# A change to a kernel

A Trainium2 kernel in raw Bass for eight cores. Each change is traced through the code before it is run; then its result is given, and at the end why.

## The inputs

From the reference program:

~~~python
kernel_name = 'mk_rec_standalone_d1_rec_r8_054f4d'
~~~

The reference program's inputs, by name, type and shape, before any split over the cores:

~~~text
r_sequence_ids: int32 [1024, 200]
r_retrieved_indices: int32 [1024, 50]
L0_rec_item_embeddings: float32 [12500, 512]
L0_rec_W_rec: float32 [512, 512]
L0_rec_b_rec: float32 [512]
L0_rec_gate_W: float32 [512, 1024]
L0_rec_gate_b: float32 [512]
L0_rec_proj_W: float32 [12500, 512]
L0_rec_proj_b: float32 [12500]
~~~

## The kernel

This version passes the check below.

~~~python
from contextlib import ExitStack
import concourse.bass as bass
from concourse import mybir
ACT = mybir.ActivationFunctionType
ALU = mybir.AluOpType
F32 = mybir.dt.float32
F32R = mybir.dt.float32r
BF16 = mybir.dt.bfloat16
I32 = mybir.dt.int32
U16 = mybir.dt.uint16
U8 = mybir.dt.uint8
FP8 = mybir.dt.float8e5
P = 128
CORES = 8
BATCH, SEQ, TOPK, ITEMS, HID = 1024, 200, 50, 12500, 512
ROWS = BATCH // CORES
KT = HID // P
HI = -(-(ITEMS + 1) // P)
TILE_HIST, TILE_RETR = SEQ // 2, TOPK // 2
TILE_IDS = TILE_HIST + TILE_RETR
LO_WORDS, HI_WORDS = P // 2, HI // 2
RETR_WEIGHT = 256
FP8_ONE, FP8_RETR_WEIGHT = 0x3C, 0x5C
NO_ITEM = 63 << 8
SIDE, DUP = 4, 4
GROUP_ROWS = 4 * [24] + [16, 8, 4, 4]
GROUP_FIRST = [sum(GROUP_ROWS[:g]) for g in range(len(GROUP_ROWS))]
GROUPS, G = len(GROUP_ROWS), max(GROUP_ROWS)
ONEHOTS = 4
ACT_GROUPS = 4
TABLE_ROWS = 8
TABLE_SPANS = [(g, r, min(r + TABLE_ROWS, GROUP_FIRST[g] + GROUP_ROWS[g]))
               for g in range(GROUPS) for r in range(GROUP_FIRST[g], GROUP_FIRST[g] + GROUP_ROWS[g], TABLE_ROWS)]
TABLES = len(TABLE_SPANS)
TABLE_SLOTS = 3
WARM_UP, BETWEEN, KEEP_BUSY = 31, {0: 4, 1: 4, 2: 4}, 5
NCOL = 512
NBLK = -(-ITEMS // NCOL)
LAST_COLS = ITEMS - (NBLK - 1) * NCOL
BIAS_P, BIAS_N = 125, 100
QUARTERS = 4
QUARTER = P // QUARTERS
BIAS_COLS = NBLK // QUARTERS * NCOL + LAST_COLS
E_UNITS = HI // 2
W_UNITS = NBLK * KT // 2
UNITS = E_UNITS + W_UNITS
RAW, EXTRA, PARTS = 16, 8, 4
TAIL = 2
COUNT_AT = 2
BIAS_STORE, BIAS_LOAD = 20, 36
GATE_AFTER = RAW - 1
EARLY_SPLITS, SPLIT_AT = 1, 1
STAGE = 3
STORES = [sum(i % STAGE == s for i in list(range(NBLK // 2)) + [NBLK // 2 - 1, NBLK // 2]) for s in range(STAGE)]
assert NBLK % QUARTERS == 1 and ROWS == P and TILE_IDS <= P and HI % 2 == 0 and BIAS_P * BIAS_N == ITEMS and TAIL < PARTS
assert SEQ < RETR_WEIGHT and TOPK < RETR_WEIGHT
assert 4 * EXTRA * 2 * HID <= 2 * G * ONEHOTS * 2 * (LO_WORDS + HI_WORDS)
EARLY = (2 * 2 * G * ONEHOTS * (LO_WORDS + HI_WORDS) + 2 * (LO_WORDS + SIDE * HI_WORDS + P + DUP * 2 * ROWS)
         + (2 * 4 + 5 * 2) * 2 * ROWS + 2 * HI * ROWS)
SPARE = EARLY - 4 * (EXTRA * 2 * HID + STAGE * 2 * NCOL + 2 * HID + 5 * KT * ROWS) - 2 * BIAS_COLS
def group_tables(g):
    return [i for i in range(TABLES) if TABLE_SPANS[i][0] == g]
def block_cols(n):
    return NCOL if n < NBLK - 1 else LAST_COLS
def raw_slot(u):
    if u < E_UNITS:
        return u % RAW
    w = (u - E_UNITS) % (RAW + EXTRA)
    return RAW + w if w < EXTRA else (E_UNITS + w - EXTRA) % RAW
def raw_before(u):
    return next((v for v in range(u - 1, -1, -1) if raw_slot(v) == raw_slot(u)), None)
def raw_loads(u):
    return sum(raw_slot(v) == raw_slot(u) for v in range(u + 1))
def load_order():
    order, w = [], E_UNITS
    for u in range(E_UNITS):
        order.append(u)
        if u == GATE_AFTER:
            order.append("gate")
        if u >= RAW + 4 and u % 4 == 0 and w < E_UNITS + EXTRA:
            order.append(w)
            w += 1
    return order + list(range(w, UNITS))
def build(nc, ids, emb, w_rec, b_rec, w_gate, b_gate, w_proj, b_proj, out):
    bias_dram = nc.dram_tensor("bias_dram", (3, ITEMS), BF16, kind="Internal").ap()
    with ExitStack() as ctx:
        def sb(name, shape, dt, stack=ctx):
            return stack.enter_context(nc.sbuf_tensor(name, shape, dt))
        def sem(name):
            return ctx.enter_context(nc.semaphore(name))
        raw = sb("raw", [P, RAW, 2 * HID], F32)
        high = sb("high", [P, PARTS, 2 * HID], F32R)
        low = sb("low", [P, PARTS, 2 * HID], F32R)
        weight = sb("weight", [P, PARTS, 2, 2, ROWS], F32R)
        ident = sb("ident", [P, P], F32)
        ones = sb("ones", [P, P], BF16)
        brec_sb = sb("brec_sb", [P, KT], F32)
        bgate_sb = sb("bgate_sb", [P, KT], F32)
        bias_sb = sb("bias_sb", [P, BIAS_N], F32)
        bias_part = sb("bias_part", [P, 3, BIAS_N], BF16)
        row_i = sb("row_i", [P, 1], I32)
        is_hist = sb("is_hist", [P, 1], F32)
        is_retr = sb("is_retr", [P, 1], F32)
        wrap = sb("wrap", [P, 1], F32)
        bad_hist = sb("bad_hist", [P, 1], F32)
        word_factor = sb("word_factor", [P, 1], F32)
        word_shift = sb("word_shift", [P, 1], F32)
        length = sb("length", [P, 1], F32)
        recip = sb("recip", [P, 1], F32)
        sigmoid_out = sb("sigmoid_out", [P, 1], F32)
        with ExitStack() as early:
            lo_word = sb("lo_word", [P, ONEHOTS, 2 * G, LO_WORDS], U16, early)
            hi_word = sb("hi_word", [P, ONEHOTS, 2 * G // SIDE, HI_WORDS, SIDE], U16, early)
            lo_ramp = sb("lo_ramp", [P, LO_WORDS], U16, early)
            hi_ramp = sb("hi_ramp", [P, HI_WORDS, SIDE], U16, early)
            column = sb("column", [P, P], U16, early)
            lo_runs = sb("lo_runs", [P, 2 * ROWS, DUP], U16, early)
            raw_ids = sb("raw_ids", [P, 2 * ROWS], I32, early)
            from_end = sb("from_end", [P, 2 * ROWS], F32, early)
            no_item = sb("no_item", [P, 2 * ROWS], BF16, early)
            mask = sb("mask", [P, 2, ROWS], BF16, early)
            item = sb("item", [P, 2 * ROWS], U16, early)
            lo_id = sb("lo_id", [P, 2 * ROWS], U16, early)
            hi_id = sb("hi_id", [P, 2 * ROWS], U16, early)
            counts = sb("counts", [P, HI, ROWS], U16, early)
        with ExitStack() as later:
            raw_extra = sb("raw_extra", [P, EXTRA, 2 * HID], F32, later)
            bias_row = sb("bias_row", [P, BIAS_COLS], BF16, later)
            stage = sb("stage", [P, STAGE, 2 * NCOL], F32, later)
            pooled = sb("pooled", [P, HID], F32, later)
            retr = sb("retr", [P, HID], F32, later)
            pooled_t = sb("pooled_t", [P, KT, ROWS], F32, later)
            retr_t = sb("retr_t", [P, KT, ROWS], F32, later)
            user = sb("user", [P, KT, ROWS], F32, later)
            gate = sb("gate", [P, KT, ROWS], F32, later)
            mix = sb("mix", [P, KT, ROWS], F32, later)
            sb("spare", [P, SPARE // 4], F32, later)
            wgate_sb = sb("wgate_sb", [P, 2 * KT, HID], F32, later)
            wrec_sb = sb("wrec_sb", [P, KT, HID], F32, later)
        mix_high, mix_low = (weight[:, slot, :, :, :].rearrange("p t w b -> p (t w) b") for slot in (0, 1))
        psum = ctx.enter_context(nc.psum_tensor("psum", [P, 8, 512], F32))
        hist_sum, retr_sum = psum[:, 0, :], psum[:, 1, :]
        table = psum[:, 2:8, :].rearrange("p (s c) (d n) -> p s (c d) n", s=TABLE_SLOTS, d=TABLE_ROWS // 2)
        valid_count = psum[:, 2, 0:1]
        pooled_turn = psum[:, 2:4, 0:2 * P].rearrange("p h (k b) -> p h k b", k=2)
        retr_turn = psum[:, 4, :].rearrange("p (k b) -> p k b", k=KT)
        user_sum = [psum[:, bank, 0:ROWS] for bank in (5, 6, 7, 0)]
        gate_sum = [psum[:, bank, 0:ROWS] for bank in (1, 2, 3, 4)]
        logits = [psum[:, bank, 0:NCOL] for bank in (5, 6, 7, 0, 1, 2, 3, 4)]
        def raw_of(u):
            s = raw_slot(u)
            return raw[:, s, :] if s < RAW else raw_extra[:, s - RAW, :]
        def width(u):
            return 2 * HID if u < E_UNITS else 2 * block_cols((u - E_UNITS) // 2)
        def cols_of(g):
            return slice(2 * GROUP_FIRST[g], 2 * (GROUP_FIRST[g] + GROUP_ROWS[g]))
        def sets_of(g):
            return 2 * GROUP_ROWS[g] // SIDE
        lo_bytes = lo_word.rearrange("p s c w -> p (s c w)").bitcast(FP8)\
            .rearrange("p (s c v) -> p s c v", s=ONEHOTS, v=P)
        hi_bytes = hi_word.rearrange("p s h j r -> p (s h j r)").bitcast(FP8)\
            .rearrange("p (s h j r c) -> p s h j r c", s=ONEHOTS, h=2 * G // SIDE, r=SIDE, c=2)
        count_bytes = counts.bitcast(U8).rearrange("p h (b c) -> p h c b", c=2)
        ids_loaded = sem("ids_loaded")
        small_loaded = sem("small_loaded")
        raw_loaded = [sem(f"raw_loaded{s}") for s in range(RAW + EXTRA)]
        weights_loaded = sem("weights_loaded")
        bias_stored = sem("bias_stored")
        bias_loaded = sem("bias_loaded")
        stored = [sem(f"stored{s}") for s in range(STAGE)]
        ramps_ready = sem("ramps_ready")
        dve_step = sem("dve_step")
        mask_ready = sem("mask_ready")
        lo_split = sem("lo_split")
        lo_spread = sem("lo_spread")
        hi_compared = sem("hi_compared")
        lo_compared = sem("lo_compared")
        late_hi_ready = sem("late_hi_ready")
        hi_ready = sem("hi_ready")
        lo_ready = sem("lo_ready")
        table_ready = sem("table_ready")
        table_taken = sem("table_taken")
        count_ready = sem("count_ready")
        length_ready = sem("length_ready")
        bias_ready = sem("bias_ready")
        high_ready = sem("high_ready")
        low_ready = sem("low_ready")
        hist_weight_ready = sem("hist_weight_ready")
        retr_weight_ready = sem("retr_weight_ready")
        early_weight_ready = sem("early_weight_ready")
        unit_used = sem("unit_used")
        hist_done = sem("hist_done")
        pooled_ready = sem("pooled_ready")
        pooled_turned = sem("pooled_turned")
        pooled_t_ready = sem("pooled_t_ready")
        retr_ready = sem("retr_ready")
        retr_turned = sem("retr_turned")
        retr_t_ready = sem("retr_t_ready")
        user_done = sem("user_done")
        user_ready = sem("user_ready")
        gate_done = sem("gate_done")
        gate_ready = sem("gate_ready")
        mix_ready = sem("mix_ready")
        block_taken = sem("block_taken")
        block = ctx.enter_context(nc.Block())
        @block.sync
        def _(sp):
            def load_unit(u):
                before = raw_before(u)
                if before is not None:
                    sp.wait_ge(low_ready, before + 1)
                elif raw_slot(u) >= RAW:
                    sp.wait_ge(unit_used, 1)
                src = emb[u] if u < E_UNITS else w_proj[u - E_UNITS]
                sp.dma_start(raw_of(u)[:, 0:width(u)], src[:, 0:width(u)]).then_inc(raw_loaded[raw_slot(u)], 16)
            sp.dma_start(raw_ids[:, :], ids).then_inc(ids_loaded, 16)
            for step in load_order():
                if step == "gate":
                    sp.dma_start(wgate_sb[:, :, :], w_gate).then_inc(weights_loaded, 16)
                    sp.dma_start(wrec_sb[:, :, :], w_rec).then_inc(weights_loaded, 16)
                else:
                    load_unit(step)
                    if step == RAW - 1:
                        sp.dma_start(brec_sb[:, :], b_rec).then_inc(small_loaded, 16)
                        sp.dma_start(bgate_sb[:, :], b_gate).then_inc(small_loaded, 16)
                        sp.dma_start(bias_sb[0:BIAS_P, :], b_proj).then_inc(small_loaded, 16)
        @block.gpsimd
        def _(pool):
            nc.gpsimd.iota(row_i[:, :], pattern=[[0, 1]], base=0, channel_multiplier=1).then_inc(ramps_ready, 1)
            nc.gpsimd.memset(ones[:, :], 1.0).then_inc(ramps_ready, 1)
            nc.gpsimd.iota(hi_ramp[:, :, :], pattern=[[2 * P, HI_WORDS], [0, SIDE]], base=P,
                           channel_multiplier=0).then_inc(ramps_ready, 1)
            nc.gpsimd.iota(lo_ramp[:, :], pattern=[[2, LO_WORDS]], base=1, channel_multiplier=0)\
                .then_inc(ramps_ready, 1)
            nc.gpsimd.iota(column[:, :], pattern=[[1, P]], base=0, channel_multiplier=0).then_inc(ramps_ready, 1)
        @block.scalar
        def _(act):
            def spread_lo(cols):
                nc.scalar.activation(lo_runs[:, cols, :],
                                     lo_id[:, cols].unsqueeze(2).broadcast_to([P, cols.stop - cols.start, DUP]),
                                     ACT.Copy).then_inc(lo_spread, 1)
            def take_table(i):
                _, first, stop = TABLE_SPANS[i]
                act.wait_ge(table_ready, i + 1)
                nc.scalar.activation(
                    counts[:, :, first:stop],
                    table[:, i % TABLE_SLOTS, 0:stop - first, 0:HI].rearrange("p b h -> p h b"),
                    ACT.Copy).then_inc(table_taken, 1)
            def hi_onehots(g):
                act.wait_ge(hi_compared, g + 1)
                words = hi_word[:, g % ONEHOTS, 0:sets_of(g)]
                nc.scalar.activation(words, words, ACT.Relu, scale=word_factor[:, :], bias=word_shift[:, :])\
                    .then_inc(hi_ready, 1)
            def retr_weight(u):
                nc.scalar.activation(weight[:, u % PARTS, :, 1, :], count_bytes[:, 2 * u:2 * u + 2, 1, :],
                                     ACT.Copy).then_inc(retr_weight_ready, 1)
            def split_high(u):
                act.wait_ge(raw_loaded[raw_slot(u)], 16 * raw_loads(u))
                if u >= PARTS:
                    act.wait_ge(unit_used, u - PARTS + 1)
                nc.scalar.activation(high[:, u % PARTS, 0:width(u)], raw_of(u)[:, 0:width(u)],
                                     ACT.Copy).then_inc(high_ready, 1)
            def store_bias():
                act.wait_ge(bias_ready, 1)
                act.dma_start(bias_dram.rearrange("j (p n) -> p j n", p=BIAS_P),
                              bias_part[0:BIAS_P, :, :]).then_inc(bias_stored, 16)
            def load_bias():
                act.wait_ge(bias_stored, 16)
                whole = bias_dram[:, 0:(NBLK - 1) * NCOL].rearrange("j (n c) -> j n c", c=NCOL)
                for r in range(QUARTERS):
                    act.dma_start(bias_row[QUARTER * r:QUARTER * r + 3, 0:NBLK // QUARTERS * NCOL],
                                  whole[:, r::QUARTERS, :]).then_inc(bias_loaded, 16)
                act.dma_start(bias_row[0:3, NBLK // QUARTERS * NCOL:], bias_dram[:, (NBLK - 1) * NCOL:])\
                    .then_inc(bias_loaded, 16)
            def take_logits(n):
                s, half = n // 2 % STAGE, n % 2
                act.wait_ge(unit_used, E_UNITS + (n + 1) * KT // 2)
                if n // 2 >= STAGE and half == 0:
                    act.wait_ge(stored[s], 16 * (n // 2 // STAGE))
                nc.scalar.activation(stage[:, s, half * NCOL:half * NCOL + block_cols(n)], logits[n % 8][:, 0:block_cols(n)],
                                     ACT.Copy).then_inc(block_taken, 1)
            def store(first, blocks):
                s = first // 2 % STAGE
                act.wait_ge(block_taken, first + blocks)
                half, cols = first % 2, sum(block_cols(n) for n in range(first, first + blocks))
                act.dma_start(out[:, first * NCOL:first * NCOL + cols],
                              stage[:, s, half * NCOL:half * NCOL + cols]).then_inc(stored[s], 16)
            act.wait_ge(ramps_ready, 2)
            nc.scalar.activation(sigmoid_out[:, :], ones[:, 0:1], ACT.Sigmoid)
            act.wait_ge(lo_split, 1)
            spread_lo(cols_of(0))
            spread_lo(slice(cols_of(0).stop, 2 * ROWS))
            for g in range(GROUPS):
                if g < ACT_GROUPS:
                    hi_onehots(g)
                if g > 0:
                    for i in group_tables(g - 1):
                        take_table(i)
                if g == SPLIT_AT:
                    for u in range(EARLY_SPLITS):
                        split_high(u)
            for i in group_tables(GROUPS - 1):
                take_table(i)
            act.wait_ge(table_taken, TABLES)
            for u in range(E_UNITS):
                if u >= EARLY_SPLITS:
                    split_high(u)
                    retr_weight(u)
                if u == BIAS_STORE:
                    store_bias()
                if u == BIAS_LOAD:
                    load_bias()
            split_high(E_UNITS)
            split_high(E_UNITS + 1)
            for half in range(2):
                act.wait_ge(pooled_turned, half + 1)
                nc.scalar.activation(pooled_t[:, 2 * half:2 * half + 2, :], pooled_turn[:, half, :, :],
                                     ACT.Copy).then_inc(pooled_t_ready, 1)
            act.wait_ge(unit_used, E_UNITS)
            nc.scalar.activation(retr[:, :], retr_sum, ACT.Copy, scale=1.0 / TOPK).then_inc(retr_ready, 1)
            act.wait_ge(small_loaded, 48)
            for o in range(KT):
                act.wait_ge(user_done, o + 1)
                nc.scalar.activation(user[:, o, :], user_sum[o], ACT.Identity,
                                     bias=brec_sb[:, o:o + 1]).then_inc(user_ready, 1)
                if o == 1:
                    act.wait_ge(retr_turned, 1)
                    nc.scalar.activation(retr_t[:, :, :], retr_turn, ACT.Copy).then_inc(retr_t_ready, 1)
            split_high(E_UNITS + 2)
            split_high(E_UNITS + 3)
            for o in range(KT):
                act.wait_ge(gate_done, o + 1)
                nc.scalar.activation(gate[:, o, :], gate_sum[o], ACT.Sigmoid,
                                     bias=bgate_sb[:, o:o + 1]).then_inc(gate_ready, 1)
            for n in range(NBLK):
                for w in (2 * n + PARTS, 2 * n + PARTS + 1):
                    if w < W_UNITS:
                        split_high(E_UNITS + w)
                    if w == 2 * n + PARTS and n >= 2 and n % 2 == 0 and n < NBLK - 1:
                        store(n - 2, 2)
                take_logits(n)
                if n >= NBLK - 3:
                    store(n, 1)
            for s in range(STAGE):
                act.wait_ge(stored[s], 16 * STORES[s])
        @block.vector
        def _(dve):
            steps = [0]
            def then(ins):
                steps[0] += 1
                ins.then_inc(dve_step, 1)
                dve.wait_ge(dve_step, steps[0])
            def find_items():
                dve.wait_ge(ids_loaded, 16)
                nc.vector.tensor_scalar(from_end[:, :], raw_ids[:, :], 0.0, wrap[:, :], ALU.is_lt, ALU.mult)\
                    .then_inc(dve_step, 1)
                nc.vector.tensor_scalar(no_item[:, :], raw_ids[:, :], 0.0, bad_hist[:, :], ALU.is_equal, ALU.mult)
                steps[0] += 1
                dve.wait_ge(dve_step, steps[0])
                then(nc.vector.scalar_tensor_tensor(raw_ids[:, :], raw_ids[:, :], is_retr[:, :], from_end[:, :],
                                                    ALU.add, ALU.add))
                then(nc.vector.scalar_tensor_tensor(item[:, :], raw_ids[:, :], float(ITEMS), no_item[:, :],
                                                    ALU.min, ALU.max))
            def split_items():
                nc.vector.tensor_scalar(lo_id[:, :], item[:, :], P - 1, None, ALU.bitwise_and).then_inc(lo_split, 1)
                then(nc.vector.tensor_scalar(hi_id[:, :], item[:, :], -P & 0x3FFF, None, ALU.bitwise_and))
            def count_ids():
                nc.vector.tensor_scalar(mask[:, :, :].rearrange("p t (s r) -> p s t r", r=SIDE),
                                        raw_ids[:, :].rearrange("p (s t r) -> p s t r", t=2, r=SIDE),
                                        0.0, None, ALU.not_equal).then_inc(mask_ready, 1)
            def compare_hi(g):
                if g >= ONEHOTS:
                    dve.wait_ge(table_ready, group_tables(g - ONEHOTS)[-1] + 1)
                shape = [P, sets_of(g), HI_WORDS, SIDE]
                ids = hi_id[:, cols_of(g)].rearrange("p (s r) -> p s r", r=SIDE)
                nc.vector.tensor_tensor(hi_word[:, g % ONEHOTS, 0:sets_of(g)],
                                        hi_ramp[:, :, :].unsqueeze(1).broadcast_to(shape),
                                        ids.unsqueeze(2).broadcast_to(shape), ALU.bitwise_xor)\
                    .then_inc(hi_compared, 1)
            def compare_lo(g):
                dve.wait_ge(lo_spread, 1 if g == 0 else 2)
                cols = cols_of(g)
                shape = [P, cols.stop - cols.start, LO_WORDS // DUP, DUP]
                nc.vector.tensor_tensor(
                    lo_word[:, g % ONEHOTS, 0:cols.stop - cols.start, :].rearrange("p c (a b) -> p c a b", b=DUP),
                    lo_ramp[:, :].rearrange("p (a b) -> p a b", b=DUP).unsqueeze(1).broadcast_to(shape),
                    lo_runs[:, cols, :].unsqueeze(2).broadcast_to(shape), ALU.bitwise_xor).then_inc(lo_compared, 1)
            def hi_onehots(g):
                dve.wait_ge(hi_compared, g + 1)
                words = hi_word[:, g % ONEHOTS, 0:sets_of(g)]
                nc.vector.tensor_scalar(words, words, word_factor[:, :], word_shift[:, :], ALU.mult, ALU.add)\
                    .then_inc(late_hi_ready, 1)
            def lo_onehots(g):
                dve.wait_ge(lo_compared, g + 1)
                words = lo_word[:, g % ONEHOTS, 0:2 * GROUP_ROWS[g], :]
                nc.vector.tensor_scalar(words, words, float(-255 * FP8_ONE), float(FP8_ONE << 8), ALU.mult, ALU.add)\
                    .then_inc(lo_ready, 1)
            def hist_weight(u):
                if u >= PARTS:
                    dve.wait_ge(high_ready, u + 1)
                nc.vector.tensor_copy(weight[:, u % PARTS, :, 0, :], count_bytes[:, 2 * u:2 * u + 2, 0, :])\
                    .then_inc(hist_weight_ready, 1)
            def split_low(u):
                dve.wait_ge(high_ready, u + 1)
                nc.vector.tensor_tensor(low[:, u % PARTS, 0:width(u)], raw_of(u)[:, 0:width(u)],
                                        high[:, u % PARTS, 0:width(u)].bitcast(F32), ALU.subtract)\
                    .then_inc(low_ready, 1)
            def split_bias():
                dve.wait_ge(small_loaded, 48)
                whole, parts = bias_sb[0:BIAS_P, :], bias_part[0:BIAS_P, :, :]
                then(nc.vector.tensor_copy(parts[:, 0, :], whole))
                then(nc.vector.tensor_tensor(whole, whole, parts[:, 0, :], ALU.subtract))
                then(nc.vector.tensor_copy(parts[:, 1, :], whole))
                then(nc.vector.tensor_tensor(whole, whole, parts[:, 1, :], ALU.subtract))
                nc.vector.tensor_copy(parts[:, 2, :], whole).then_inc(bias_ready, 1)
            dve.wait_ge(ramps_ready, 1)
            then(nc.vector.tensor_scalar(is_hist[:, :], row_i[:, :], float(TILE_HIST), None, ALU.is_lt))
            then(nc.vector.tensor_scalar(wrap[:, :], is_hist[:, :], float(-ITEMS), float(ITEMS), ALU.mult, ALU.add))
            nc.vector.tensor_scalar(is_retr[:, :], is_hist[:, :], -1.0, 1.0, ALU.mult, ALU.add)
            nc.vector.tensor_scalar(bad_hist[:, :], is_hist[:, :], float(NO_ITEM), None, ALU.mult)
            then(nc.vector.tensor_scalar(word_shift[:, :], is_hist[:, :], float((FP8_ONE - FP8_RETR_WEIGHT) << 8),
                                         float(FP8_RETR_WEIGHT << 8), ALU.mult, ALU.add))
            then(nc.vector.tensor_scalar(word_factor[:, :], word_shift[:, :], -255 / 256 / P, None, ALU.mult))
            find_items()
            split_items()
            dve.wait_ge(ramps_ready, 4)
            compare_hi(0)
            for g in range(GROUPS):
                compare_lo(g)
                if g >= ACT_GROUPS:
                    hi_onehots(g)
                if g + 1 < GROUPS:
                    compare_hi(g + 1)
                lo_onehots(g)
            for u in range(EARLY_SPLITS):
                split_low(u)
            dve.wait_ge(table_taken, TABLES)
            for u in range(E_UNITS):
                hist_weight(u)
                if u < EARLY_SPLITS:
                    nc.vector.tensor_copy(weight[:, u % PARTS, :, 1, :], count_bytes[:, 2 * u:2 * u + 2, 1, :])\
                        .then_inc(early_weight_ready, 1)
                else:
                    split_low(u)
                if u == COUNT_AT:
                    count_ids()
                    dve.wait_ge(ramps_ready, 5)
                    nc.vector.tensor_tensor(ident[:, :], column[:, :], row_i[:, :].broadcast_to([P, P]),
                                            ALU.is_equal)
                if u == COUNT_AT + 4:
                    dve.wait_ge(count_ready, 1)
                    then(nc.vector.tensor_scalar(length[:, :], valid_count, 1.0, None, ALU.max))
                    nc.vector.reciprocal(recip[:, :], length[:, :]).then_inc(length_ready, 1)
                if u == BIAS_STORE - 4:
                    split_bias()
            split_low(E_UNITS)
            split_low(E_UNITS + 1)
            dve.wait_ge(hist_done, 1)
            dve.wait_ge(length_ready, 1)
            for half in range(2):
                cols = slice(half * HID // 2, (half + 1) * HID // 2)
                nc.vector.tensor_scalar(pooled[:, cols], hist_sum[:, cols], recip[:, :], None, ALU.mult)\
                    .then_inc(pooled_ready, 1)
            dve.wait_ge(retr_t_ready, 1)
            for o in range(KT):
                dve.wait_ge(user_ready, o + 1)
                nc.vector.tensor_tensor(mix[:, o, :], user[:, o, :], retr_t[:, o, :], ALU.subtract)\
                    .then_inc(dve_step, 1)
            steps[0] += KT
            split_low(E_UNITS + 2)
            split_low(E_UNITS + 3)
            dve.wait_ge(dve_step, steps[0])
            for o in range(KT):
                dve.wait_ge(gate_ready, o + 1)
                then(nc.vector.tensor_tensor(mix[:, o, :], mix[:, o, :], gate[:, o, :], ALU.mult))
                then(nc.vector.tensor_tensor(mix[:, o, :], mix[:, o, :], retr_t[:, o, :], ALU.add))
                then(nc.vector.tensor_copy(mix_high[:, o, :], mix[:, o, :]))
                nc.vector.tensor_tensor(mix_low[:, o, :], mix[:, o, :], mix_high[:, o, :].bitcast(F32),
                                        ALU.subtract).then_inc(mix_ready, 1)
            for u in range(E_UNITS + PARTS, UNITS):
                split_low(u)
        @block.tensor
        def _(pe):
            def make_tables(g):
                pe.wait_ge(lo_ready, g + 1)
                if g < ACT_GROUPS:
                    pe.wait_ge(hi_ready, g + 1)
                else:
                    pe.wait_ge(late_hi_ready, g - ACT_GROUPS + 1)
                for i in group_tables(g):
                    if i >= TABLE_SLOTS:
                        pe.wait_ge(table_taken, i - TABLE_SLOTS + 1)
                    for row in range(*TABLE_SPANS[i][1:]):
                        b, j = row - GROUP_FIRST[g], row - TABLE_SPANS[i][1]
                        for t in range(2):
                            half, r = 2 * (b // SIDE) + t, b % SIDE
                            last = nc.tensor.matmul(table[:, i % TABLE_SLOTS, j, 0:HI],
                                                    lo_bytes[0:TILE_IDS, g % ONEHOTS, half * SIDE + r, :],
                                                    hi_bytes[0:TILE_IDS, g % ONEHOTS, half, :, r, :],
                                                    start=t == 0, stop=t == 1)
                    last.then_inc(table_ready, 1)
            def sum_unit(u, which):
                if which == 1:
                    if u < EARLY_SPLITS:
                        pe.wait_ge(early_weight_ready, u + 1)
                    else:
                        pe.wait_ge(retr_weight_ready, u - EARLY_SPLITS + 1)
                to = (hist_sum, retr_sum)[which]
                for t in range(2):
                    tile = 2 * u + t
                    for part in (high, low):
                        last = nc.tensor.matmul(
                            to, weight[:, u % PARTS, t, which, :],
                            part[:, u % PARTS, t * HID:(t + 1) * HID],
                            start=tile == 0 and part is high, stop=tile == HI - 1 and part is low)
                return last
            def add_bias(first):
                for n in range(first, min(first + QUARTERS, NBLK)):
                    if n >= len(logits):
                        pe.wait_ge(block_taken, n - len(logits) + 1)
                    rows = slice(QUARTER * (n % QUARTERS), QUARTER * (n % QUARTERS) + 3)
                    col = n // QUARTERS * NCOL
                    nc.tensor.matmul(logits[n % 8][:, 0:block_cols(n)], ones[rows, :],
                                     bias_row[rows, col:col + block_cols(n)], start=True, stop=False)
            def keep_busy(times):
                for _ in range(times):
                    nc.tensor.matmul(hist_sum.rearrange("p (a b) -> p a b", b=P), ones[:, :],
                                     ones[:, :].unsqueeze(1).broadcast_to([P, HID // P, P]), start=True, stop=True)
            pe.wait_ge(ramps_ready, 2)
            keep_busy(WARM_UP)
            for g in range(GROUPS):
                make_tables(g)
                keep_busy(BETWEEN.get(g, 0))
            keep_busy(KEEP_BUSY)
            pe.wait_ge(table_taken, TABLES)
            for u in range(E_UNITS - TAIL):
                pe.wait_ge(low_ready, u + 1)
                pe.wait_ge(hist_weight_ready, u + 1)
                sum_unit(u, 0)
                sum_unit(u, 1).then_inc(unit_used, 1)
                if u == COUNT_AT + 2:
                    pe.wait_ge(mask_ready, 1)
                    nc.tensor.matmul(valid_count, mask[0:TILE_HIST, 0, :], ones[0:TILE_HIST, 0:1], start=True, stop=False)
                    nc.tensor.matmul(valid_count, mask[0:TILE_HIST, 1, :], ones[0:TILE_HIST, 0:1], start=False, stop=True)\
                        .then_inc(count_ready, 1)
            for u in range(E_UNITS - TAIL, E_UNITS):
                pe.wait_ge(low_ready, u + 1)
                pe.wait_ge(hist_weight_ready, u + 1)
                last = sum_unit(u, 0)
            last.then_inc(hist_done, 1)
            for u in range(E_UNITS - TAIL, E_UNITS - 1):
                sum_unit(u, 1).then_inc(unit_used, 1)
            for k in range(KT):
                pe.wait_ge(pooled_ready, k // 2 + 1)
                last = nc.tensor.transpose(pooled_turn[:, k // 2, k % 2, :], pooled[:, k * P:(k + 1) * P], ident[:, :])
                if k % 2 == 1:
                    last.then_inc(pooled_turned, 1)
            sum_unit(E_UNITS - 1, 1).then_inc(unit_used, 1)
            pe.wait_ge(weights_loaded, 32)
            pe.wait_ge(pooled_t_ready, 2)
            for o in range(KT):
                for k in range(KT):
                    last = nc.tensor.matmul(user_sum[o], wrec_sb[:, k, o * P:(o + 1) * P], pooled_t[:, k, :],
                                            start=k == 0, stop=k == KT - 1)
                last.then_inc(user_done, 1)
                if o == 0:
                    pe.wait_ge(retr_ready, 1)
                    for k in range(KT):
                        last = nc.tensor.transpose(retr_turn[:, k, :], retr[:, k * P:(k + 1) * P], ident[:, :])
                    last.then_inc(retr_turned, 1)
            pe.wait_ge(retr_t_ready, 1)
            for o in range(KT):
                for k in range(KT):
                    nc.tensor.matmul(gate_sum[o], wgate_sb[:, KT + k, o * P:(o + 1) * P], retr_t[:, k, :],
                                     start=k == 0, stop=False)
            for o in range(KT):
                for k in range(KT):
                    if o == 0:
                        pe.wait_ge(user_ready, k + 1)
                    last = nc.tensor.matmul(gate_sum[o], wgate_sb[:, k, o * P:(o + 1) * P], user[:, k, :],
                                            start=False, stop=k == KT - 1)
                last.then_inc(gate_done, 1)
            pe.wait_ge(bias_loaded, 16 * (QUARTERS + 1))
            add_bias(0)
            for n in range(NBLK):
                if n % QUARTERS == QUARTERS // 2:
                    add_bias(n + QUARTERS // 2)
                cols, to = block_cols(n), logits[n % 8][:, 0:block_cols(n)]
                for k in range(KT):
                    u, t = E_UNITS + (n * KT + k) // 2, k % 2
                    if n == 0:
                        pe.wait_ge(mix_ready, k + 1)
                    pe.wait_ge(low_ready, u + 1)
                    w_high, w_low = (part[:, u % PARTS, t * cols:(t + 1) * cols] for part in (high, low))
                    nc.tensor.matmul(to, mix_high[:, k, :], w_high, start=False, stop=False)
                    nc.tensor.matmul(to, mix_high[:, k, :], w_low, start=False, stop=False)
                    last = nc.tensor.matmul(to, mix_low[:, k, :], w_high, start=False, stop=k == KT - 1)
                    if t == 1:
                        last.then_inc(unit_used, 1)
def kernel(**inputs):
    import numpy as np
    import concourse.bacc as bacc
    from concourse.bass_utils import run_bass_kernel_spmd
    x = {k: np.asarray(v) for k, v in inputs.items()}
    seq, retr = x["r_sequence_ids"], x["r_retrieved_indices"]
    ids = np.zeros((2, P, BATCH), seq.dtype)
    ids[:, :TILE_HIST] = seq.T.reshape(2, TILE_HIST, BATCH)
    ids[:, TILE_HIST:TILE_IDS] = retr.T.reshape(2, TILE_RETR, BATCH)
    ids = ids.reshape(2, P, CORES, ROWS // SIDE, SIDE).transpose(2, 1, 3, 0, 4).reshape(CORES, P, 2 * ROWS)
    emb = x["L0_rec_item_embeddings"]
    emb_p = np.zeros((HI * P, HID), emb.dtype)
    emb_p[0] = emb[0]
    emb_p[1:1 + ITEMS] = emb
    emb_p = np.ascontiguousarray(emb_p.reshape(E_UNITS, 2, P, HID).transpose(0, 2, 1, 3)).reshape(E_UNITS, P, 2 * HID)
    w_rec = np.ascontiguousarray(x["L0_rec_W_rec"].T.reshape(KT, P, HID).transpose(1, 0, 2))
    w_gate = np.ascontiguousarray(x["L0_rec_gate_W"].T.reshape(2 * KT, P, HID).transpose(1, 0, 2))
    w_t = x["L0_rec_proj_W"].T.reshape(2, 2, P, ITEMS).transpose(0, 2, 1, 3)
    w_proj = np.zeros((W_UNITS, P, 2 * NCOL), w_t.dtype)
    for n in range(NBLK):
        cols = block_cols(n)
        w_proj[2 * n:2 * n + 2, :, :2 * cols] = w_t[..., n * NCOL:n * NCOL + cols].reshape(2, P, 2 * cols)
    shared = {
        "emb": emb_p, "w_rec": w_rec,
        "b_rec": np.ascontiguousarray(x["L0_rec_b_rec"].reshape(KT, P).T), "w_gate": w_gate,
        "b_gate": np.ascontiguousarray(x["L0_rec_gate_b"].reshape(KT, P).T), "w_proj": w_proj,
        "b_proj": np.ascontiguousarray(x["L0_rec_proj_b"].reshape(BIAS_P, BIAS_N)),
    }
    arrays = [{"ids": np.ascontiguousarray(ids[c]), **shared} for c in range(CORES)]
    nc = bacc.Bacc("TRN2", target_bir_lowering=False, num_devices=CORES)
    args = [nc.dram_tensor(n, a.shape, mybir.dt.from_np(a.dtype), kind="ExternalInput").ap()
            for n, a in arrays[0].items()]
    out = nc.dram_tensor("logits", (ROWS, ITEMS), F32, kind="ExternalOutput").ap()
    build(nc, *args, out)
    r = run_bass_kernel_spmd(nc, arrays, core_ids=list(range(CORES)))
    return np.concatenate([r.results[c]["logits"] for c in range(CORES)], axis=0)
~~~

## The check

Each version is built for the chip and then run in the instruction-level simulator with its race detector on. The run must end, and the outputs must be finite and agree with the reference within bounds. A version can fail by a data race, a semaphore race, a deadlock, NaN or inf, wrong values, a read of memory that it has not written, or a refusal by the build. The simulator fills memory that was never written with NaN and refuses most reads of bytes that still belong to an earlier tile.

## Change 1, to the kernel above

~~~diff
--- before.py
+++ after.py
@@ -37,22 +37,24 @@
 NCOL = 512
 NBLK = -(-ITEMS // NCOL)
 LAST_COLS = ITEMS - (NBLK - 1) * NCOL
-BIAS_P, BIAS_N = 125, 100
 QUARTERS = 4
 QUARTER = P // QUARTERS
 BIAS_COLS = NBLK // QUARTERS * NCOL + LAST_COLS
+BIAS_ROWS = QUARTER * (QUARTERS - 1) + 3
 E_UNITS = HI // 2
 W_UNITS = NBLK * KT // 2
 UNITS = E_UNITS + W_UNITS
 RAW, EXTRA, PARTS = 16, 8, 4
 TAIL = 2
 COUNT_AT = 2
-BIAS_STORE, BIAS_LOAD = 20, 36
+BIAS_LOAD, BIAS_PIECE = 21, 1024
+BIAS_PIECES = NBLK // QUARTERS * NCOL // BIAS_PIECE + 1
+BIAS_CUTS = range(14, 14 + 4 * 2 * BIAS_PIECES, 4)
 GATE_AFTER = RAW - 1
 EARLY_SPLITS, SPLIT_AT = 1, 1
 STAGE = 3
 STORES = [sum(i % STAGE == s for i in list(range(NBLK // 2)) + [NBLK // 2 - 1, NBLK // 2]) for s in range(STAGE)]
-assert NBLK % QUARTERS == 1 and ROWS == P and TILE_IDS <= P and HI % 2 == 0 and BIAS_P * BIAS_N == ITEMS and TAIL < PARTS
+assert NBLK % QUARTERS == 1 and ROWS == P and TILE_IDS <= P and HI % 2 == 0 and TAIL < PARTS
 assert SEQ < RETR_WEIGHT and TOPK < RETR_WEIGHT
 assert 4 * EXTRA * 2 * HID <= 2 * G * ONEHOTS * 2 * (LO_WORDS + HI_WORDS)
 EARLY = (2 * 2 * G * ONEHOTS * (LO_WORDS + HI_WORDS) + 2 * (LO_WORDS + SIDE * HI_WORDS + P + DUP * 2 * ROWS)
@@ -82,7 +84,6 @@
             w += 1
     return order + list(range(w, UNITS))
 def build(nc, ids, emb, w_rec, b_rec, w_gate, b_gate, w_proj, b_proj, out):
-    bias_dram = nc.dram_tensor("bias_dram", (3, ITEMS), BF16, kind="Internal").ap()
     with ExitStack() as ctx:
         def sb(name, shape, dt, stack=ctx):
             return stack.enter_context(nc.sbuf_tensor(name, shape, dt))
@@ -96,8 +97,8 @@
         ones = sb("ones", [P, P], BF16)
         brec_sb = sb("brec_sb", [P, KT], F32)
         bgate_sb = sb("bgate_sb", [P, KT], F32)
-        bias_sb = sb("bias_sb", [P, BIAS_N], F32)
-        bias_part = sb("bias_part", [P, 3, BIAS_N], BF16)
+        row_j = sb("row_j", [P, 1], I32)
+        beyond = sb("beyond", [P, 2], F32)
         row_i = sb("row_i", [P, 1], I32)
         is_hist = sb("is_hist", [P, 1], F32)
         is_retr = sb("is_retr", [P, 1], F32)
@@ -138,6 +139,7 @@
             wgate_sb = sb("wgate_sb", [P, 2 * KT, HID], F32, later)
             wrec_sb = sb("wrec_sb", [P, KT, HID], F32, later)
         mix_high, mix_low = (weight[:, slot, :, :, :].rearrange("p t w b -> p (t w) b") for slot in (0, 1))
+        whole_bias, last_bias = stage.rearrange("p s c -> p (s c)"), pooled[:, 0:LAST_COLS]
         psum = ctx.enter_context(nc.psum_tensor("psum", [P, 8, 512], F32))
         hist_sum, retr_sum = psum[:, 0, :], psum[:, 1, :]
         table = psum[:, 2:8, :].rearrange("p (s c) (d n) -> p s (c d) n", s=TABLE_SLOTS, d=TABLE_ROWS // 2)
@@ -147,6 +149,13 @@
         user_sum = [psum[:, bank, 0:ROWS] for bank in (5, 6, 7, 0)]
         gate_sum = [psum[:, bank, 0:ROWS] for bank in (1, 2, 3, 4)]
         logits = [psum[:, bank, 0:NCOL] for bank in (5, 6, 7, 0, 1, 2, 3, 4)]
+        def bias_piece(piece):
+            first = piece * BIAS_PIECE
+            if piece < BIAS_PIECES - 1:
+                whole = whole_bias[0:BIAS_ROWS, first:first + BIAS_PIECE]
+            else:
+                whole = last_bias[0:3, :]
+            return bias_row[0:whole.shape[0], first:first + whole.shape[1]], whole
         def raw_of(u):
             s = raw_slot(u)
             return raw[:, s, :] if s < RAW else raw_extra[:, s - RAW, :]
@@ -165,7 +174,9 @@
         small_loaded = sem("small_loaded")
         raw_loaded = [sem(f"raw_loaded{s}") for s in range(RAW + EXTRA)]
         weights_loaded = sem("weights_loaded")
-        bias_stored = sem("bias_stored")
+        bias_cleared = sem("bias_cleared")
+        bias_rounded = sem("bias_rounded")
+        bias_cut = sem("bias_cut")
         bias_loaded = sem("bias_loaded")
         stored = [sem(f"stored{s}") for s in range(STAGE)]
         ramps_ready = sem("ramps_ready")
@@ -182,7 +193,6 @@
         table_taken = sem("table_taken")
         count_ready = sem("count_ready")
         length_ready = sem("length_ready")
-        bias_ready = sem("bias_ready")
         high_ready = sem("high_ready")
         low_ready = sem("low_ready")
         hist_weight_ready = sem("hist_weight_ready")
@@ -213,6 +223,15 @@
                     sp.wait_ge(unit_used, 1)
                 src = emb[u] if u < E_UNITS else w_proj[u - E_UNITS]
                 sp.dma_start(raw_of(u)[:, 0:width(u)], src[:, 0:width(u)]).then_inc(raw_loaded[raw_slot(u)], 16)
+            def load_bias():
+                sp.wait_ge(bias_cleared, 2)
+                blocks = b_proj[0:(NBLK - 1) * NCOL].rearrange("(n c) -> n c", c=NCOL)
+                for r in range(QUARTERS):
+                    of = blocks[r::QUARTERS, :].unsqueeze(0)
+                    sp.dma_start(whole_bias[QUARTER * r:QUARTER * r + 3, :].rearrange("p (n c) -> p n c", c=NCOL),
+                                 of.broadcast_to([3, NBLK // QUARTERS, NCOL])).then_inc(bias_loaded, 16)
+                sp.dma_start(last_bias[0:3, :],
+                             b_proj[(NBLK - 1) * NCOL:].unsqueeze(0).broadcast_to([3, LAST_COLS])).then_inc(bias_loaded, 16)
             sp.dma_start(raw_ids[:, :], ids).then_inc(ids_loaded, 16)
             for step in load_order():
                 if step == "gate":
@@ -220,10 +239,11 @@
                     sp.dma_start(wrec_sb[:, :, :], w_rec).then_inc(weights_loaded, 16)
                 else:
                     load_unit(step)
+                    if step == BIAS_LOAD:
+                        load_bias()
                     if step == RAW - 1:
                         sp.dma_start(brec_sb[:, :], b_rec).then_inc(small_loaded, 16)
                         sp.dma_start(bgate_sb[:, :], b_gate).then_inc(small_loaded, 16)
-                        sp.dma_start(bias_sb[0:BIAS_P, :], b_proj).then_inc(small_loaded, 16)
         @block.gpsimd
         def _(pool):
             nc.gpsimd.iota(row_i[:, :], pattern=[[0, 1]], base=0, channel_multiplier=1).then_inc(ramps_ready, 1)
@@ -233,6 +253,17 @@
             nc.gpsimd.iota(lo_ramp[:, :], pattern=[[2, LO_WORDS]], base=1, channel_multiplier=0)\
                 .then_inc(ramps_ready, 1)
             nc.gpsimd.iota(column[:, :], pattern=[[1, P]], base=0, channel_multiplier=0).then_inc(ramps_ready, 1)
+            pool.wait_ge(unit_used, 1)
+            pool.wait_ge(mask_ready, 1)
+            nc.gpsimd.memset(whole_bias, 0.0).then_inc(bias_cleared, 1)
+            nc.gpsimd.memset(last_bias, 0.0).then_inc(bias_cleared, 1)
+            pool.wait_ge(bias_loaded, 16 * (QUARTERS + 1))
+            for part in range(3):
+                for piece in range(BIAS_PIECES):
+                    if part > 0:
+                        pool.wait_ge(bias_cut, BIAS_PIECES * (part - 1) + piece + 1)
+                    rounded, whole = bias_piece(piece)
+                    nc.gpsimd.tensor_copy(rounded, whole).then_inc(bias_rounded, 1)
         @block.scalar
         def _(act):
             def spread_lo(cols):
@@ -260,18 +291,6 @@
                     act.wait_ge(unit_used, u - PARTS + 1)
                 nc.scalar.activation(high[:, u % PARTS, 0:width(u)], raw_of(u)[:, 0:width(u)],
                                      ACT.Copy).then_inc(high_ready, 1)
-            def store_bias():
-                act.wait_ge(bias_ready, 1)
-                act.dma_start(bias_dram.rearrange("j (p n) -> p j n", p=BIAS_P),
-                              bias_part[0:BIAS_P, :, :]).then_inc(bias_stored, 16)
-            def load_bias():
-                act.wait_ge(bias_stored, 16)
-                whole = bias_dram[:, 0:(NBLK - 1) * NCOL].rearrange("j (n c) -> j n c", c=NCOL)
-                for r in range(QUARTERS):
-                    act.dma_start(bias_row[QUARTER * r:QUARTER * r + 3, 0:NBLK // QUARTERS * NCOL],
-                                  whole[:, r::QUARTERS, :]).then_inc(bias_loaded, 16)
-                act.dma_start(bias_row[0:3, NBLK // QUARTERS * NCOL:], bias_dram[:, (NBLK - 1) * NCOL:])\
-                    .then_inc(bias_loaded, 16)
             def take_logits(n):
                 s, half = n // 2 % STAGE, n % 2
                 act.wait_ge(unit_used, E_UNITS + (n + 1) * KT // 2)
@@ -306,10 +325,6 @@
                 if u >= EARLY_SPLITS:
                     split_high(u)
                     retr_weight(u)
-                if u == BIAS_STORE:
-                    store_bias()
-                if u == BIAS_LOAD:
-                    load_bias()
             split_high(E_UNITS)
             split_high(E_UNITS + 1)
             for half in range(2):
@@ -318,7 +333,7 @@
                                      ACT.Copy).then_inc(pooled_t_ready, 1)
             act.wait_ge(unit_used, E_UNITS)
             nc.scalar.activation(retr[:, :], retr_sum, ACT.Copy, scale=1.0 / TOPK).then_inc(retr_ready, 1)
-            act.wait_ge(small_loaded, 48)
+            act.wait_ge(small_loaded, 32)
             for o in range(KT):
                 act.wait_ge(user_done, o + 1)
                 nc.scalar.activation(user[:, o, :], user_sum[o], ACT.Identity,
@@ -405,14 +420,12 @@
                 nc.vector.tensor_tensor(low[:, u % PARTS, 0:width(u)], raw_of(u)[:, 0:width(u)],
                                         high[:, u % PARTS, 0:width(u)].bitcast(F32), ALU.subtract)\
                     .then_inc(low_ready, 1)
-            def split_bias():
-                dve.wait_ge(small_loaded, 48)
-                whole, parts = bias_sb[0:BIAS_P, :], bias_part[0:BIAS_P, :, :]
-                then(nc.vector.tensor_copy(parts[:, 0, :], whole))
-                then(nc.vector.tensor_tensor(whole, whole, parts[:, 0, :], ALU.subtract))
-                then(nc.vector.tensor_copy(parts[:, 1, :], whole))
-                then(nc.vector.tensor_tensor(whole, whole, parts[:, 1, :], ALU.subtract))
-                nc.vector.tensor_copy(parts[:, 2, :], whole).then_inc(bias_ready, 1)
+            def cut_bias(step):
+                part, piece = divmod(step, BIAS_PIECES)
+                dve.wait_ge(bias_rounded, step + 1)
+                rounded, whole = bias_piece(piece)
+                nc.vector.scalar_tensor_tensor(whole, rounded, beyond[0:whole.shape[0], part:part + 1], whole,
+                                               ALU.mult, ALU.add).then_inc(bias_cut, 1)
             dve.wait_ge(ramps_ready, 1)
             then(nc.vector.tensor_scalar(is_hist[:, :], row_i[:, :], float(TILE_HIST), None, ALU.is_lt))
             then(nc.vector.tensor_scalar(wrap[:, :], is_hist[:, :], float(-ITEMS), float(ITEMS), ALU.mult, ALU.add))
@@ -451,8 +464,13 @@
                     dve.wait_ge(count_ready, 1)
                     then(nc.vector.tensor_scalar(length[:, :], valid_count, 1.0, None, ALU.max))
                     nc.vector.reciprocal(recip[:, :], length[:, :]).then_inc(length_ready, 1)
-                if u == BIAS_STORE - 4:
-                    split_bias()
+                if u == COUNT_AT + 1:
+                    then(nc.vector.tensor_scalar(row_j[:, :], row_i[:, :], QUARTER - 1, None, ALU.bitwise_and))
+                    for part in range(2):
+                        then(nc.vector.tensor_scalar(beyond[:, part:part + 1], row_j[:, :], float(part + 1), -1.0,
+                                                     ALU.is_ge, ALU.mult))
+                if u in BIAS_CUTS:
+                    cut_bias(BIAS_CUTS.index(u))
             split_low(E_UNITS)
             split_low(E_UNITS + 1)
             dve.wait_ge(hist_done, 1)
@@ -515,7 +533,7 @@
                             start=tile == 0 and part is high, stop=tile == HI - 1 and part is low)
                 return last
             def add_bias(first):
-                for n in range(first, min(first + QUARTERS, NBLK)):
+                for n in range(first, first + QUARTERS + (first + QUARTERS == NBLK - 1)):
                     if n >= len(logits):
                         pe.wait_ge(block_taken, n - len(logits) + 1)
                     rows = slice(QUARTER * (n % QUARTERS), QUARTER * (n % QUARTERS) + 3)
@@ -580,10 +598,10 @@
                     last = nc.tensor.matmul(gate_sum[o], wgate_sb[:, k, o * P:(o + 1) * P], user[:, k, :],
                                             start=False, stop=k == KT - 1)
                 last.then_inc(gate_done, 1)
-            pe.wait_ge(bias_loaded, 16 * (QUARTERS + 1))
+            pe.wait_ge(bias_rounded, 3 * BIAS_PIECES)
             add_bias(0)
             for n in range(NBLK):
-                if n % QUARTERS == QUARTERS // 2:
+                if n % QUARTERS == QUARTERS // 2 and n + QUARTERS < NBLK:
                     add_bias(n + QUARTERS // 2)
                 cols, to = block_cols(n), logits[n % 8][:, 0:block_cols(n)]
                 for k in range(KT):
@@ -623,7 +641,7 @@
         "emb": emb_p, "w_rec": w_rec,
         "b_rec": np.ascontiguousarray(x["L0_rec_b_rec"].reshape(KT, P).T), "w_gate": w_gate,
         "b_gate": np.ascontiguousarray(x["L0_rec_gate_b"].reshape(KT, P).T), "w_proj": w_proj,
-        "b_proj": np.ascontiguousarray(x["L0_rec_proj_b"].reshape(BIAS_P, BIAS_N)),
+        "b_proj": np.ascontiguousarray(x["L0_rec_proj_b"]),
     }
     arrays = [{"ids": np.ascontiguousarray(ids[c]), **shared} for c in range(CORES)]
     nc = bacc.Bacc("TRN2", target_bir_lowering=False, num_devices=CORES)
~~~

### Trace

1. Hunks in order.
 - Constants: `BIAS_P`/`BIAS_N` go. `BIAS_ROWS` = 32*3+3 = 99, `BIAS_PIECES` = 3072//1024+1 = 4, `BIAS_CUTS` = 14, 18, ..., 42 (8 values).
 - `bias_dram`, `bias_sb` and `bias_part` go; `row_j` and `beyond` come.
 - `whole_bias` is a view of `stage`; `last_bias` is `pooled[:, 0:212]`.
 - `bias_piece` pairs `bias_row` with these views.
 - Semaphores: `bias_cleared`, `bias_rounded`, `bias_cut` in; `bias_stored`, `bias_ready` out.
 - SP: `load_bias` after unit 21, and one fewer small load.
 - Pool: two memsets and 12 copies.
 - ACT: store and load of the bias go; the small wait drops to 32.
 - DVE: `cut_bias`, `row_j`, `beyond`.
 - PE: new `add_bias` range, new wait on `bias_rounded`.
 - Host: `b_proj` becomes 1-D with 12500 elements.

2. Shapes of the load. `b_proj[0:12288]` becomes [24, 512], and `blocks[r::4]` is [6, 512], broadcast to [3, 6, 512]. The destination rows 32r..32r+2 of `whole_bias` hold 3*1024 = 3072 = 6*512 columns. The last piece is [3, 212] on both sides. Every destination element is named once and only the source repeats, which the Trainium skill on DMA allows. Shapes agree.

3. Small loads. Two loads of 16 remain, so `act.wait_ge(small_loaded, 32)` is the full count. The DVE wait for 48 left with `split_bias`. No orphan wait remains.

4. Liveness. Does SP stall in `sp.wait_ge(bias_cleared, 2)`? Pool needs `unit_used` 1 and `mask_ready` 1. These need units 0 to 2, all loaded before step 21. Pool then waits for `bias_loaded` 80, which SP issues at once. DVE step s waits for `bias_rounded` s+1. For s = 0..3 no cut is needed; for s = 4 Pool needs `bias_cut` 1, made by DVE at u = 14. The last Pool copy needs cut 8, made at u = 42. No cycle.

5. Arithmetic of the cuts. `row_j` = row & 31 and `beyond[:, part]` = -(row_j >= part+1). Row 0 keeps the whole bias, row 1 subtracts one rounding and row 2 subtracts two. The last Pool round gives rows b1, b2, b3. For rows 3..31 the memset gives zeros, so nothing is unwritten over 0:99. `beyond` is written at u = 3, before u = 14, with `then` waits. The numbers are right if the buffers are undisturbed.

6. `add_bias`. first = 0 covers 0..3. n = 2, 6, ..., 18 give first = 4, 8, ..., 20. For first = 20 the extra term is 1 (24 == NBLK-1), so 20..24. n = 22 is skipped since 26 < 25 is false. Block 24 at n = 18 waits for `block_taken` 17, which comes from take_logits(16) and of PE's work needs only block 16's matmuls, already issued. Covered once each.

7. The central question is what early bytes `stage` and `pooled` cover, since `stage` is now written at about unit 2 instead of in the logits phase. Early offsets in bytes per partition:
 - lo_word 0..24576, hi_word ..43392, lo_ramp ..43520, hi_ramp ..43912
 - column ..44168, lo_runs ..46216, raw_ids ..47240, from_end ..48264
 - no_item ..48776, mask 48776..49288, item ..49800, lo_id ..50312, hi_id ..50824
 - counts 50824..75912

 The sum equals `EARLY` = 75912. Later offsets: raw_extra 0..32768, bias_row ..39336, stage 39336..51624, pooled 51624..53672. Rounding starts to 32 bytes shifts both sides by 24 and changes nothing. The two stacks start at the same base, which the assert on `EXTRA` and the `SPARE` formula also presume.

8. So `nc.gpsimd.memset(whole_bias, 0.0)` writes over `mask`. Who still reads `mask`? PE does: `if u == COUNT_AT + 2`, that is u = 4, `matmul(valid_count, mask[0:TILE_HIST, 0, :], ...)`, after `pe.wait_ge(mask_ready, 1)`. Pool's own waits are `unit_used` 1 (PE has done unit 0) and `mask_ready` 1 (DVE has written the mask at u = 2). Both Pool and PE follow the writer, and nothing orders the PE read against the Pool write. `count_ready`, which would mark the end of the read, is not among Pool's waits. This is a read/write race on 48776..49288. On a likely timing the memset lands before unit 4 and on a chip every `length` becomes 1, so the values would be wrong too.

9. Does `column` meet the same fate? It lies at 43912..44168, inside `stage`. DVE increments `mask_ready` in `count_ids()` and only afterwards issues `tensor_tensor(ident[:, :], column[:, :], ...)`. Pool may begin on that increment. A second unordered pair.

10. `counts`: `last_bias` is bytes 51624..52472, that is offsets 800..1648 of counts, h = 3..6 at 256 bytes each. h = 6 belongs to unit 3. DVE `hist_weight(3)` and ACT `retr_weight(3)` read `count_bytes[:, 6:8]` after `mask_ready` is raised at u = 2. The memset of `last_bias` is not ordered after them. A third pair.

11. The tail: the last Pool copy (part 2, piece 3) reads `last_bias`. DVE writes `pooled[:, cols]` after waiting only for `hist_done` and `length_ready`. No DVE wait reaches `bias_rounded` 12, since its last wait is 8. A fourth pair, though much apart in time. `stage` itself is safe at the end: take_logits waits for `unit_used` from matmuls behind `pe.wait_ge(bias_rounded, 3 * BIAS_PIECES)`.

12. Operand rules: GpSimd touches only SBUF; the `scalar_tensor_tensor` operands all start at partition 0, so the quadrant hazard of the Trainium skill on VectorE does not arise. No build refusal is seen.

13. Weighing: the mask overlap is structural and present on every schedule, because no chain of waits joins the PE read to the Pool memset; `column` and `counts` add to it. The race detector should report it before outputs are compared. Wrong values are what a chip could give. The forecast is a data race.

Verdict before the run: it fails with a data race (chance of passing: 4 in 100).

### Result

The version failed with a data race.

~~~text
RaceCondition: Single-core race (core 0)
WRITE(stage) without proper synchronization with prior op READ(column) which is DVE instruction #49, but this WRITE is only synchronized with DVE instructions through #48.
Prior Instruction I-874 : DVE TensorTensor wait:S[ramps_ready]>=5 out=[dt.float32@ident_set:[[128, 128], [1, 128]]] in=[dt.uint16@column_set:[[128, 128], [1, 128]], dt.int32@row_i_set:[[1, 128], [0, 128]]] op=AluOpType.is_equal 
Current Instruction I-254 :  PL Memset wait:S[mask_ready]>=1 out=[dt.float32@stage_set:[[3072, 128], [1, 3072]]] mode=Const constant=0  update:S[bias_cleared]++1
  Fil
~~~

## Trying a fix

Step 9 found it: READ(column), I-874 and DVE #49, follows the `mask_ready` increment that releases Pool's memset I-254, synchronized only through #48. `count_ready` also covers steps 8 and 10. Step 11's pair needs DVE to wait for all 12 roundings before writing `pooled`.

~~~diff
--- before.py
+++ after.py
@@ -255,5 +255,5 @@
             nc.gpsimd.iota(column[:, :], pattern=[[1, P]], base=0, channel_multiplier=0).then_inc(ramps_ready, 1)
             pool.wait_ge(unit_used, 1)
-            pool.wait_ge(mask_ready, 1)
+            pool.wait_ge(count_ready, 1)
             nc.gpsimd.memset(whole_bias, 0.0).then_inc(bias_cleared, 1)
             nc.gpsimd.memset(last_bias, 0.0).then_inc(bias_cleared, 1)
@@ -476,4 +476,5 @@
             dve.wait_ge(hist_done, 1)
             dve.wait_ge(length_ready, 1)
+            dve.wait_ge(bias_rounded, 3 * BIAS_PIECES)
             for half in range(2):
                 cols = slice(half * HID // 2, (half + 1) * HID // 2)
~~~

PE raises `count_ready` after unit 4 and both mask matmuls, behind `hist_weight_ready` 5 and `retr_weight_ready` 4, so the reads of `column`, `mask` and `counts` rows 0 to 6 precede the memsets. Those five units need no bias, and cut 8 at u = 42 precedes the new DVE wait, so no cycle appears. The remaining risk is a fault that the early stop hid. Chance of passing: 90 in 100.

The patched version passed the check.

The run confirms that the two waits together pass the check; the version was not run on a chip. By the code, `count_ready` cures the pairs of steps 8 to 10, and the `bias_rounded` wait cures that of step 11, though no run tested either hunk alone. What is given up is clearing the bias buffers beside units 1 to 4. Pool's `unit_used` wait is now redundant, and no further place needs mending.

## Why change 1 failed

A write must follow every earlier read of its bytes, and a semaphore raised before a read does not order that read. The rule comes from the message and the code.

The original kernel first wrote `stage` in `take_logits` and `pooled` after `hist_done`, both far behind the last reads of the early bytes under them.

The skill's architecture page calls unsynchronised access by independent engines a real hazard, so a chip could build a wrong `ident` or count from a cleared `column` or `mask`.

The trace in hindsight. Step 9 names the reported pair. Step 8 ranked `mask` first, a real race the message does not name. Its "On a likely timing" rests on a guess, as does step 7's 32-byte rounding. Step 10 finds a real race but is short: `last_bias` spans h = 3 to 6, and h = 4 and 5 belong to unit 2, so ACT's `retr_weight(2)` was exposed too. `retr_weight(1)` was not, because it precedes `split_high(2)`, which DVE's `split_low(2)` awaits before `mask_ready` is raised. The step's "after `mask_ready`" holds for DVE alone, since ACT never waits on that semaphore. Step 11's fault follows from the code, but no run reported it; the patched version closes it with its own wait. The result settles that the two stacks overlap.

To carry over. When a buffer that shares bytes with an earlier phase is first written sooner, list every earlier tensor under its byte range and check that the writer's waits follow the last reader of each; a semaphore raised just before such a read does not cover it.
